# A change to a kernel

A Trainium2 kernel in raw Bass. Each change is traced through the code before it is run; then its result is given, and at the end why.

## The inputs

From the reference program:

~~~python
kernel_name = 'mk_seq_preln_d1_jaxref_r4_07a966'
~~~

The reference program's inputs, by name, type and shape:

~~~text
L0_attn_x: float32 [4, 512, 512]
L0_attn_Wq: float32 [512, 512]
L0_attn_bq: float32 [512]
L0_attn_Bq: float32 [16, 512]
L0_attn_Aq: float32 [512, 16]
L0_attn_Wk: float32 [512, 512]
L0_attn_bk: float32 [512]
L0_attn_Bk: float32 [16, 512]
L0_attn_Ak: float32 [512, 16]
L0_attn_Wv: float32 [512, 512]
L0_attn_bv: float32 [512]
L0_attn_Bv: float32 [16, 512]
L0_attn_Av: float32 [512, 16]
L0_attn_Wo: float32 [512, 512]
L0_attn_bo: float32 [512]
L0_attn_Bo: float32 [16, 512]
L0_attn_Ao: float32 [512, 16]
L0_ffn_w_gate: float32 [512, 2048]
L0_ffn_w_up: float32 [512, 2048]
L0_ffn_w_down: float32 [2048, 512]
~~~

## The kernel

This version passes the check below. Parts that the changes do not touch are left out, as marked.

~~~python
from contextlib import ExitStack
import concourse.bass as bass
import concourse.mybir as mybir
P = 128
F32 = mybir.dt.float32
F32R = mybir.dt.float32r
BF16 = mybir.dt.bfloat16
ALU = mybir.AluOpType
ACT = mybir.ActivationFunctionType
AX = mybir.AxisListType
BATCHES, L, D = 4, 512, 512
HEADS, HD, RANK = 16, 32, 16
FF = 2048
KT = D // P
TT = L // P
KK = L // P
GH = P // HD
GROUPS = HEADS // GH
NT = BATCHES * TT
J = 4
SB = FF // (J * P)
LORA = 8.0 / RANK
SCALE = HD ** -0.5
EPS = 1e-5
STACK = 3 * HD
UNITS = KK * GH
LAST = BATCHES - 1
PJ_LN, PJ_V, PJ_O = TT, TT, TT
AT_LN = 0
AT_Q0 = AT_LN + PJ_LN
AT_V = AT_Q0 + 2
AT_Q1 = AT_V + PJ_V
AT_Q = (AT_Q0, AT_Q1, AT_Q1 + 2)
PJ_START = AT_Q1 + 4
PJ_BODY = 2 * GROUPS + PJ_LN + PJ_V + PJ_O
STACK_DMAS = 16 * 3 * GH
M_AFTER = [0, 0] + [1] * 12 + [2, 2]
LN_AFTER = {9: 2, 11: 3}
STATS_AFTER, NORMALISE_AFTER = (8, 5), (14, 8)
def pj_use(what, slot=0):
    if what in ("q", "k"):
        return (0, 6, 8, 10)[slot] + (what == "k")
    return {"ln": 2, "v": 12, "o": 16}[what]
def block_kernel(nc, x, wqkvo, lora_b, lora_a, bias_cols, bo_rows, w_gu, w_down, out):
    x2_dram = nc.dram_tensor("x2_dram", [NT, P, D], F32, kind="Internal").ap()
    x2_flat = x2_dram.rearrange("t p d -> (t p d)")
    x_rows = x.rearrange("p t d -> p (t d)")
    w_gu_rows = w_gu.rearrange("p s j a n -> p (s j a n)")
    w_down_rows = w_down.rearrange("p s j d -> p (s j d)")
    start = -(-nc.sbuf_base // 64) * 64
    with ExitStack() as ctx:
        def sb(name, at_kb, shape, dt=F32):
            return nc.alloc_sbuf_tensor_at(name, [P] + shape, dt, offset=start + int(at_kb * 1024))
        def sem(name):
            return ctx.enter_context(nc.semaphore(name))
        w_hi = [sb(f"w_hi_{n}", 16 * i, [KT, D], F32R) for i, n in enumerate("qkvo")]
        w_lo = [sb(f"w_lo_{n}", 16 * i + 8, [KT, D], F32R) for i, n in enumerate("qkvo")]
        w_raw = [sb(f"w_raw_{n}", 16 * i + 8, [KT, D]) for i, n in enumerate("qkvo")]
        xnT_hi = sb("xnT_hi", 64, [KT, L], F32R)
        xnT_lo = sb("xnT_lo", 72, [KT, L], F32R)
        qk_parts = sb("qk_parts", 80, [4, L], F32R)
        Q_HI, Q_LO, K_LO, K_HI = range(4)
        qk_parts1 = sb("qk_parts1", 128, [4, L], F32R)
        x_in = sb("x_in", 88, [2, D])
        x_res = sb("x_res", 92, [2, D])
        probs = sb("probs", 96, [2, GH, L])
        oT_hi = sb("oT_hi", 96, [GROUPS, L], F32R)
        oT_lo = sb("oT_lo", 104, [GROUPS, L], F32R)
        x_first = sb("x_first", 96, [TT, D])
        p_sum = sb("p_sum", 112, [GH, L])
        v_sb = sb("v_sb", 120, [KK, D])
        o_raw = sb("o_raw", 128, [GROUPS, L])
        recip = sb("recip", 136, [L])
        bo_sb = sb("bo_sb", 138, [D])
        stacks = [sb(f"stack{g}", 140 + 16 * g, [2, GH, L], F32R) for g in range(GROUPS)]
        lora_stack = sb("lora_stack", 172, [2, 4, D], F32R)
        lora_raw = sb("lora_raw", 188, [2, 4, D])
        ident = sb("ident", 204, [P])
        row_max = sb("row_max", 204.5, [P], F32R)
        stats = sb("stats", 205, [4, 6])
        mv = sb("mv", 205.25, [TT, 2])
        rstd = sb("rstd", 205.5, [TT])
        neg_half = sb("neg_half", 205.75, [TT])
        var_eps = sb("var_eps", 206, [TT])
        neg_max = sb("neg_max", 206.25, [2, UNITS])
        bias = sb("bias", 206.5, [3, KT])
        ones = sb("ones", 206.75, [HD])
        gu_hi = sb("gu_hi", 0, [J, 2, KT * P], F32R)
        gu_lo = sb("gu_lo", 16, [J, 2, KT * P], F32R)
        gu_raw = sb("gu_raw", 16, [J, 2, KT * P])
        dn_hi = sb("dn_hi", 32, [J, D], F32R)
        dn_lo = sb("dn_lo", 40, [J, D], F32R)
        dn_raw = sb("dn_raw", 40, [J, D])
        h = sb("h", 48, [J, L])
        h_abs = sb("h_abs", 56, [J, L])
        y = sb("y", 64, [NT, D])
        hT_hi = sb("hT_hi", 96, [J, L], F32R)
        hT_lo = sb("hT_lo", 104, [J, L], F32R)
        silu = sb("silu", 112, [2, L])
        pair_max = sb("pair_max", 116, [2, L])
        pair_min = sb("pair_min", 120, [2, L])
        first_wins = sb("first_wins", 124, [2, L], BF16)
        both_01 = sb("both_01", 126, [L], BF16)
        both_23 = sb("both_23", 127, [L], BF16)
        tilt = sb("tilt", 130, [L], BF16)
        wins_up = sb("wins_up", 126, [2, L], BF16)
        wins_down = sb("wins_down", 128, [2, L], BF16)
        xn2 = sb("xn2", 132, [TT, D])
        xn2T_hi = sb("xn2T_hi", 140, [KT, NT * P], F32R)
        xn2T_lo = sb("xn2T_lo", 172, [KT, NT * P], F32R)
        banks = [ctx.enter_context(nc.psum_tensor(f"bank{i}", [P, 512], F32)) for i in range(8)]
        ps_s, ps_m, ps_pj, ps_o, ps_sum = banks[0:2], banks[2:4], banks[4:6], banks[6], banks[7]
# ... lines 113 to 121 left out
        stats_step, var_ready, rstd_ready = sem("stats_step"), sem("var_ready"), sem("rstd_ready")
        w_hi_done, w_lo_done = [[sem(f"w_{part}_done_{n}") for n in "qkvo"] for part in ("hi", "lo")]
        x_in_loaded = [sem(f"x_in_loaded{i}") for i in range(2)]
        xn_ready = sem("xn_ready")
        pj_ready, pj_done = sem("pj_ready"), sem("pj_done")
        xnT_hi_done, qk_hi_done = sem("xnT_hi_done"), sem("qk_hi_done")
        stack_loaded = [sem(f"stack_loaded{g}") for g in range(GROUPS)]
        row_loaded = sem("row_loaded")
        m_ready, m_done = sem("m_ready"), sem("m_done")
        maxT_ready, maxT_done = sem("maxT_ready"), sem("maxT_done")
        s_ready, exp_done = sem("s_ready"), sem("exp_done")
        pv_done, psum_added = sem("pv_done"), sem("psum_added")
        sum_ready, recip_done, o_raw_done = sem("sum_ready"), sem("recip_done"), sem("o_raw_done")
        oT_hi_done, oT_lo_done = sem("oT_hi_done"), sem("oT_lo_done")
        x_res_loaded = [sem(f"x_res_loaded{i}") for i in range(2)]
        x_res_ready = sem("x_res_ready")
        x2_stored = [sem(f"x2_stored{i}") for i in range(2)]
        gu_loaded = [sem(f"gu_loaded{j}") for j in range(J)]
        dn_loaded = sem("dn_loaded")
        ffw_hi, ffw_lo = sem("ffw_hi"), sem("ffw_lo")
        x2_back = [sem(f"x2_back{c}") for c in range(BATCHES)]
        stats2_step, var2_ready, rstd2_ready = sem("stats2_step"), sem("var2_ready"), sem("rstd2_ready")
        xn2_ready, xn2T_ready = sem("xn2_ready"), sem("xn2T_ready")
        xn2T_hi_done, xn2T_done = sem("xn2T_hi_done"), sem("xn2T_done")
        gate_ready, up_ready = sem("gate_ready"), sem("up_ready")
        silu_done, h_ready, abs_done = sem("silu_done"), sem("h_ready"), sem("abs_done")
        mask_step, h_kept = sem("mask_step"), sem("h_kept")
        hT_hi_done, hT_lo_done = sem("hT_hi_done"), sem("hT_lo_done")
        down_ready, y_done = sem("down_ready"), sem("y_done")
        out_stored = sem("out_stored")
        def per_batch(body, eng, loop):
            body(0, True, False)
            with loop(1, LAST) as b:
                body(b, False, False)
            body(LAST, False, True)
        def per_block(step, loop):
            step(0, True, False)
            with loop(1, SB - 1) as s:
                step(s, False, False)
            step(SB - 1, False, True)
# ... lines 162 to 169 left out
        def next_group(slot, b):
            return (slot + 1, b) if slot < GROUPS - 1 else (0, b + 1)
        def pj(b, what, slot=0, t=0):
            n = pj_use(what, slot)
            if isinstance(b, int) and b == LAST and what == "o":
                n = 2
            return PJ_START + PJ_BODY * b + n + t, (n + t) % 2
        block = ctx.enter_context(nc.Block())
        @block.sync
        def _(sp):
# ... lines 180 to 185 left out
            for m in range(4):
                sp.dma_start(w_raw[m][:], wqkvo[m]).then_inc(w_loaded[m], 16)
                if m == 0:
                    sp.dma_start(bias[:], bias_cols).then_inc(bias_loaded, 16)
            sp.dma_start(bo_sb[:], bo_rows).then_inc(bo_loaded, 16)
            def held(value):
                return value if isinstance(value, int) else sp.snap(value)
            def stack(g, split, parts=qk_parts):
                sp.wait_ge(pj_done, split)
                for j in range(GH):
                    for row, (of_q, of_k) in enumerate(((Q_HI, K_HI), (Q_HI, K_LO), (Q_LO, K_HI))):
                        sp.dma_start(stacks[g][row * HD:(row + 1) * HD, :, j, :].bitcast(F32),
                                     parts[j * HD:(j + 1) * HD, of_q:of_k + 1:of_k - of_q, :].bitcast(F32))\
                          .then_inc(stack_loaded[g], 16)
            def load_x_in(b, t, transposed):
                at = held(((b + 1) * TT + t) * D)
                sp.wait_ge(pj_ready, transposed)
                sp.dma_start(x_in[:, t % 2, :], x_rows[:, bass.ds(at, D)]).then_inc(x_in_loaded[t % 2], 16)
            for g in range(3):
                if g == 1:
                    for t in range(2):
                        load_x_in(0, t, AT_LN + TT)
                stack(g, AT_Q[g] + 2, qk_parts1 if g == 1 else qk_parts)
            def body(b, first, last):
                for slot in range(GROUPS):
                    if not last and slot == 0:
                        for t in range(2 if first else 0, TT):
                            load_x_in(b, t, held(pj(b, "ln", 0, t - 2)[0] + 1) if t >= 2 else
                                      held(pj(b - 1, "ln", 0, t + 2)[0] + 1))
                    if slot == 0 or not last:
                        stack((slot + 3) % GROUPS, held(pj(b, "k", slot)[0] + 1))
                    if last and slot == 1:
                        sp.wait_ge(pj_ready, pj(b, "k", 0)[0] + 1)
                        for j in range(J):
                            sp.dma_start(gu_raw[:, j], w_gu[:, 0, j]).then_inc(gu_loaded[j], 16)
                        sp.dma_start(dn_raw[:], w_down[:, 0]).then_inc(dn_loaded, 16)
                        sp.wait_ge(stack_loaded[3], STACK_DMAS * BATCHES)
                        for c in range(BATCHES - 1):
                            if c == BATCHES - 2:
                                for i in range(2):
                                    sp.wait_ge(x2_stored[i], 16 * 2 * (BATCHES - 1))
                            sp.dma_start(y[:, c * TT:(c + 1) * TT, :],
                                         x2_dram[c * TT:(c + 1) * TT].rearrange("t p d -> p t d")).then_inc(x2_back[c], 16)
                for t in range(TT):
                    if t < 2:
                        at, stored = held((b * TT + t) * D), held(32 * b)
                        if not first:
                            sp.wait_ge(x2_stored[t], stored)
                        sp.dma_start(x_res[:, t, :], x_rows[:, bass.ds(at, D)]).then_inc(x_res_loaded[t], 16)
                for t in range(TT):
                    computed, at = held(pj(b, "o", 0, t)[0] + 1), held((b * TT + t) * P * D)
                    sp.wait_ge(pj_done, computed)
                    sp.dma_start(x2_flat[bass.ds(at, P * D)].rearrange("(p d) -> p d", p=P),
                                 x_res[:, t % 2, :]).then_inc(x2_stored[t % 2], 16)
                    if t < 2:
                        at, stored = held((b * TT + t + 2) * D), held(32 * b + 16)
                        sp.wait_ge(x2_stored[t], stored)
                        sp.dma_start(x_res[:, t, :], x_rows[:, bass.ds(at, D)]).then_inc(x_res_loaded[t], 16)
            per_batch(body, sp, sp.Fori)
            for i in range(2):
                sp.wait_ge(x2_stored[i], 32 * BATCHES)
            sp.dma_start(y[:, LAST * TT:, :], x2_dram[LAST * TT:].rearrange("t p d -> p t d")).then_inc(x2_back[LAST], 16)
            def block_step(s, first, last):
                if not first:
                    done, at = held(16 * s), held(s * J * D)
                    sp.wait_ge(down_ready, done)
                    sp.dma_start(dn_raw[:].rearrange("p j d -> p (j d)"), w_down_rows[:, bass.ds(at, J * D)]).then_inc(dn_loaded, 16)
                if not last:
                    for j in range(J):
                        done, at = held(16 * s + 12 + j + 1), held(((s + 1) * J + j) * 2 * KT * P)
                        sp.wait_ge(up_ready, done)
                        sp.dma_start(gu_raw[:, j].rearrange("p a n -> p (a n)"), w_gu_rows[:, bass.ds(at, 2 * KT * P)]).then_inc(gu_loaded[j], 16)
            per_block(block_step, sp.Fori)
            for c in range(BATCHES):
                sp.wait_ge(y_done, NT * (SB - 1) + TT * (c + 1))
                sp.dma_start(out[:, c * TT:(c + 1) * TT, :], y[:, c * TT:(c + 1) * TT, :]).then_inc(out_stored, 16)
            sp.wait_ge(out_stored, 16 * BATCHES)
        @block.tensor
        def _(pe):
            def three(dst, a_hi, a_lo, b_hi, b_lo, first, last):
                nc.tensor.matmul(dst, a_hi, b_hi, start=first, stop=False)
                nc.tensor.matmul(dst, a_hi, b_lo, start=False, stop=False)
                return nc.tensor.matmul(dst, a_lo, b_hi, start=False, stop=last)
            def pj_free(use):
                if not isinstance(use, int) or use >= 2:
                    pe.wait_ge(pj_done, use - 1)
            def project_q(m, g, use, bank, tiles=range(KT)):
                if 0 in tiles:
                    pj_free(use)
# ... lines 275 to 277 left out
                if KT - 1 in tiles:
                    last.then_inc(pj_ready, 1)
            def project_v(t, use, bank):
                pj_free(use)
                for c in range(KT):
                    last = three(ps_pj[bank][:], xnT_hi[:, c, t * P:(t + 1) * P], xnT_lo[:, c, t * P:(t + 1) * P],
                                 w_hi[2][:, c, :], w_lo[2][:, c, :], c == 0, c == KT - 1)
                last.then_inc(pj_ready, 1)
            def transpose_x(t, use, bank):
                pj_free(use)
                for c in range(KT):
                    last = nc.tensor.transpose(ps_pj[bank][:, c * P:(c + 1) * P], x_in[:, t % 2, c * P:(c + 1) * P], ident[:])
                last.then_inc(pj_ready, 1)
            def maxima_tile(g, u, n):
                j, t = u // TT, u % TT
                if not isinstance(n, int) or n >= 2:
                    pe.wait_ge(m_done, n - 1)
                nc.tensor.matmul(ps_m[u % 2][:], stacks[g][0:STACK, 0, j, t * P:(t + 1) * P], stacks[g][0:STACK, 1, j, :],
                                 start=True, stop=True).then_inc(m_ready, 1)
# ... lines 297 to 301 left out
            def neg_max_of(group):
                return neg_max[:, GPAR[0], :]
            GPAR = [0]
# ... lines 305 to 318 left out
            lora(range(6, 10))
            pe.wait_ge(pj_done, AT_LN + TT)
            pe.wait_ge(w_lo_done[0], KT)
            project_q(0, 0, AT_Q[0], AT_Q[0] % 2)
# ... lines 323 to 340 left out
            def body(b, first, last):
                for slot in range(GROUPS):
                    group = GROUPS * b + slot
                    nslot, nb = next_group(slot, b)
                    maxima = not (last and slot == GROUPS - 1)
                    m_next = 0
                    pe.wait_ge(row_loaded, 16 * (group + 1))
                    for u in range(UNITS):
                        kt, j = u // GH, u % GH
                        n = UNITS * group + u
                        if not (first and slot == 0 and u < 2):
                            pe.wait_ge(exp_done, n - 1)
                        s = nc.tensor.matmul(ps_s[u % 2][:], stacks[slot][0:STACK + 1, 1, j, kt * P:(kt + 1) * P],
                                             stacks[slot][0:STACK + 1, 0, j, :], start=True, stop=True)
                        s.then_inc(s_ready, 1)
                        if slot == 1 and not last and u in LN_AFTER:
                            t = LN_AFTER[u]
                            pe.wait_ge(xn_ready, TT * (b + 1) + t + 1)
                            transpose_x(t, *pj(b, "ln", 0, t))
                        if maxima:
                            for _ in range(M_AFTER[u]):
                                if m_next == 0:
                                    pe.wait_ge(stack_loaded[nslot], STACK_DMAS * (nb + 1))
                                maxima_tile(nslot, m_next, UNITS * (group + 1) + m_next)
                                m_next += 1
                        if u in (5, 9, 13):
                            weigh(b, slot, group, (u - 5) // GH)
                    project = slot == 0 or not last
                    if project:
                        if slot == 1:
                            pe.wait_ge(pj_done, pj(b, "ln", 0, TT - 1)[0] + 1)
                        project_q(0, (slot + 3) % GROUPS, *pj(b, "q", slot), range(0, 1))
                    if maxima:
                        GPAR[0] = (slot + 1) % 2
                        transpose_max(group + 1)
                    weigh(b, slot, group, KK - 1)
                    if maxima:
                        pe.wait_ge(maxT_done, group + 2)
                    else:
                        pe.wait_ge(recip_done, group)
                    pe.wait_ge(psum_added, 2 * GH * (group + 1))
                    for j in range(GH):
                        nc.tensor.matmul(ps_sum[j * HD:(j + 1) * HD, :], ones[:], p_sum[:, j, :], start=True, stop=False)
# ... lines 384 to 399 left out
                for t in range(TT):
                    o_use, bank = pj(b, "o", 0, t)
                    pj_free(o_use)
                    for g in range(GROUPS):
                        last_mm = three(ps_pj[bank][:], oT_hi[:, g, t * P:(t + 1) * P], oT_lo[:, g, t * P:(t + 1) * P],
                                        w_hi[3][:, g, :], w_lo[3][:, g, :], g == 0, g == GROUPS - 1)
                    last_mm.then_inc(pj_ready, 1)
            def weigh(b, slot, group, kt):
                pe.wait_ge(exp_done, UNITS * group + GH * (kt + 1))
                if kt == 0:
                    if not isinstance(group, int) or group >= 1:
                        pe.wait_ge(o_raw_done, group)
                    if slot == 0:
                        v_at = AT_V + TT - 1 if isinstance(b, int) and b == 0 else pj(b - 1, "v", 0, TT - 1)[0]
                        pe.wait_ge(pj_done, v_at + 1)
                for j in range(GH):
                    head = slot * GH + j
                    mm = nc.tensor.matmul(ps_o[j * HD:(j + 1) * HD, :], v_sb[:, kt, head * HD:(head + 1) * HD],
                                          probs[:, kt % 2, j, :], start=kt == 0, stop=kt == KK - 1)
                mm.then_inc(pv_done, 1)
# ... lines 420 to 443 left out
            def block_step(s, first, last):
                for c in range(BATCHES):
                    q = BATCHES * s + c
                    if first:
                        pe.wait_ge(xn2T_done, TT * (c + 1))
                    for j in range(J):
                        n = J * q + j
                        if c == 0:
                            pe.wait_ge(ffw_lo, 5 * s + j + 1)
                        for part, (dst, freed, ready) in enumerate(((ps_gate, silu_done, gate_ready), (ps_up, h_ready, up_ready))):
                            if not first or n >= 2:
                                pe.wait_ge(freed, n - 1)
                            for k in range(KT):
                                mm = three(dst[j % 2][:], gu_hi[:, j, part, k * P:(k + 1) * P], gu_lo[:, j, part, k * P:(k + 1) * P],
                                           xn2T_hi[:, k, c * L:(c + 1) * L], xn2T_lo[:, k, c * L:(c + 1) * L],
                                           k == 0, k == KT - 1)
                            mm.then_inc(ready, 1)
                        if first and j == 1 and c < BATCHES - 1:
                            transpose_xn2(c + 1)
                    if first and c >= 1:
                        pe.wait_ge(xn2T_done, min(TT * (c + 2), NT))
                    if c:
                        down(q - 1, s, c - 1)
                    elif not first:
                        down(q - 1, s - 1, BATCHES - 1)
# ... lines 469 to 471 left out
        def _(pool):
            nc.gpsimd.memset(ident[:], 0.0).then_inc(ident_zeroed, 1)
            nc.gpsimd.memset(lora_raw[0:STACK, 1], 0.0).then_inc(lora_zeroed[1], 1)
            pool.wait_ge(lora_zeroed[1], 1)
            nc.gpsimd.memset(neg_half[:], -0.5).then_inc(consts_ready, 1)
            nc.gpsimd.memset(ones[:], 1.0).then_inc(consts_ready, 1)
            pool.wait_ge(ident_zeroed, 1)
            nc.gpsimd.affine_select(out=ident[:], in_=ident[:], compare_op=ALU.not_equal, fill=1.0, base=0,
                                    pattern=[[-1, P]], channel_multiplier=1).then_inc(consts_ready, 1)
            def inverse_deviation(n, at):
                pool.wait_ge(var_ready, n + 1)
                nc.gpsimd.tensor_tensor(rstd[:, at], var_eps[:, at], neg_half[:, at], ALU.pow).then_inc(rstd_ready, 1)
            def weight_lo(m):
                for c in range(KT):
                    pool.wait_ge(w_hi_done[m], c + 1)
                    nc.gpsimd.tensor_tensor(w_lo[m][:, c], w_raw[m][:, c], w_hi[m][:, c].bitcast(F32), ALU.subtract)\
                      .then_inc(w_lo_done[m], 1)
            for g in range(GROUPS):
                pool.wait_ge(consts_ready, 3 + g)
                nc.gpsimd.memset(stacks[g][STACK:STACK + 1, 1, :, :].bitcast(F32), 1.0).then_inc(consts_ready, 1)
            pool.wait_ge(consts_ready, 3 + GROUPS)
            inverse_deviation(0, slice(0, TT))
            pool.wait_ge(rstd_ready, 1)
            split_lora_lo(pool, nc.gpsimd, 1)
            pool.wait_ge(lora_lo[1], 2)
            weight_lo(0)
            weight_lo(2)
            weight_lo(3)
            def body(b, first, last):
                for slot in range(GROUPS):
                    group = GROUPS * b + slot
                    for kt in range(1, KK - 1):
                        if slot < 2 and not last and kt == 2 - slot:
                            inverse_deviation(2 * b + slot + 1, slice(2 * slot, 2 * slot + 2))
                        for j in range(GH):
                            pool.wait_ge(exp_done, UNITS * group + GH * kt + j + 1)
                            if kt == 1:
                                if not isinstance(group, int) or group >= 1:
                                    pool.wait_ge(sum_ready, group)
                                a = probs[:, 0, j, :]
                            else:
                                pool.wait_ge(psum_added, 2 * GH * group + GH * (kt - 2) + j + 1)
                                a = p_sum[:, j, :]
                            nc.gpsimd.tensor_tensor(p_sum[:, j, :], a, probs[:, kt % 2, j, :], ALU.add).then_inc(psum_added, 1)
                if first:
                    pool.wait_ge(bo_loaded, 16)
                for t in range(TT):
                    pool.wait_ge(x_res_loaded[t % 2], 32 * b + 16 * (t // 2 + 1))
                    nc.gpsimd.tensor_tensor(x_res[:, t % 2, :], x_res[:, t % 2, :], bo_sb[:], ALU.add).then_inc(x_res_ready, 1)
            per_batch(body, pool, pool.Fori)
            def split_gu(s, j):
                pool.wait_ge(ffw_hi, 5 * s + j + 1)
                nc.gpsimd.tensor_tensor(gu_lo[:, j], gu_raw[:, j], gu_hi[:, j].bitcast(F32), ALU.subtract).then_inc(ffw_lo, 1)
            def split_dn(s):
                pool.wait_ge(ffw_hi, 5 * s + 5)
                nc.gpsimd.tensor_tensor(dn_lo[:], dn_raw[:], dn_hi[:].bitcast(F32), ALU.subtract).then_inc(ffw_lo, 1)
            def pow2(c):
                pool.wait_ge(var2_ready, c + 1)
                nc.gpsimd.tensor_tensor(rstd[:, 0:TT], var_eps[:, 0:TT], neg_half[:, 0:TT], ALU.pow).then_inc(rstd2_ready, 1)
            for j in range(J):
                split_gu(0, j)
# ... lines 533 to 536 left out
            def block_step(s, first, last):
                if not first:
                    split_dn(s)
                if not last:
                    for j in range(J):
                        split_gu(s + 1, j)
            per_block(block_step, pool.Fori)
        @block.scalar
        def _(act):
            def hi_of(dst, src, bias_col=None):
                if bias_col is None:
                    return nc.scalar.activation(dst, src, ACT.Copy)
                return nc.scalar.activation(dst, src, ACT.Identity, bias=bias_col)
            def xnT_part(t, use, bank):
                act.wait_ge(pj_ready, use + 1)
                hi_of(xnT_hi[:, :, t * P:(t + 1) * P],
                      ps_pj[bank][:].rearrange("p (c n) -> p c n", c=KT)).then_inc(xnT_hi_done, 1)
            def qk_part(m, g, use, bank, parts=qk_parts):
                act.wait_ge(pj_ready, use + 1)
                hi_of(parts[:, (Q_HI, K_HI)[m], :], ps_pj[bank][:], bias[:, m, g:g + 1]).then_inc(qk_hi_done, 1)
            def max_row(slot, group):
                act.wait_ge(maxT_ready, group + 1)
# ... lines 559 to 564 left out
            def weight_hi(m):
                for c in range(KT):
                    act.wait_ge(lora_done, KT * m + c + 1)
                    hi_of(w_hi[m][:, c], w_raw[m][:, c]).then_inc(w_hi_done[m], 1)
# ... lines 569 to 587 left out
            def body(b, first, last):
                for slot in range(GROUPS):
                    group = GROUPS * b + slot
                    nslot, nb = next_group(slot, b)
                    maxima = not (last and slot == GROUPS - 1)
                    for u in range(UNITS):
                        kt, j = u // GH, u % GH
                        n = UNITS * group + u
                        act.wait_ge(s_ready, n + 1)
                        if not (first and slot == 0 and kt < 2):
                            if j == 0:
                                act.wait_ge(pv_done, KK * group + kt - 1)
                            if kt == 1:
                                if j == 0:
                                    act.wait_ge(sum_ready, group)
                            else:
                                act.wait_ge(psum_added, 2 * GH * group + (j + 1 if kt else j + 1 - GH))
                        nc.scalar.activation(probs[:, kt % 2, j, :], ps_s[u % 2][:], ACT.Exp, scale=SCALE).then_inc(exp_done, 1)
                        if slot == 1 and not last and u in LN_AFTER:
                            xnT_part(LN_AFTER[u], *pj(b, "ln", 0, LN_AFTER[u]))
                    if maxima:
                        max_row(nslot, group + 1)
                    if slot == 0 or not last:
                        prev = (slot + 2) % GROUPS
                        act.wait_ge(stack_loaded[prev], STACK_DMAS * (b + (1 if slot < 2 else 2)))
                        qk_part(0, (slot + 3) % GROUPS, *pj(b, "q", slot))
                        qk_part(1, (slot + 3) % GROUPS, *pj(b, "k", slot))
                    if slot == 0 and not last:
                        for t in range(2):
                            xnT_part(t, *pj(b, "ln", 0, t))
                    if last and slot == 2:
                        ffn_weights(0)
                act.wait_ge(o_raw_done, GROUPS * (b + 1))
                for g in range(GROUPS):
                    hi_of(oT_hi[:, g, :], o_raw[:, g, :], bias[:, 2, g:g + 1]).then_inc(oT_hi_done, 1)
            def gu_hi_part(s, j):
                act.wait_ge(gu_loaded[j], 16 * (s + 1))
                hi_of(gu_hi[:, j], gu_raw[:, j]).then_inc(ffw_hi, 1)
            def dn_hi_part(s):
                act.wait_ge(dn_loaded, 16 * (s + 1))
                hi_of(dn_hi[:], dn_raw[:]).then_inc(ffw_hi, 1)
            def ffn_weights(s):
                for j in range(J):
                    gu_hi_part(s, j)
                dn_hi_part(s)
# ... lines 633 to 639 left out
            def block_step(s, first, last):
                for c in range(BATCHES):
                    q = BATCHES * s + c
                    def gate(j):
                        n = J * q + j
                        act.wait_ge(gate_ready, n + 1)
                        if not first or n >= 2:
                            act.wait_ge(h_ready, n - 1)
                        nc.scalar.activation(silu[:, j % 2, :], ps_gate[j % 2][:], ACT.Silu).then_inc(silu_done, 1)
                    def size(j):
                        act.wait_ge(h_ready, J * q + j + 1)
                        if not first or c >= 1:
                            act.wait_ge(mask_step, 10 * (q - 1) + 3)
                        nc.scalar.activation(h_abs[:, j, :], h[:, j, :], ACT.Abs).then_inc(abs_done, 1)
                    gate(0)
                    gate(1)
                    if c == 1 and not first:
                        dn_hi_part(s)
                    size(0)
                    if first and c < BATCHES - 1:
                        xn2T_part(c + 1)
                    gate(2)
                    size(1)
                    gate(3)
                    size(2)
                    if c == BATCHES - 1 and not last:
                        gu_hi_part(s + 1, 0)
                        gu_hi_part(s + 1, 1)
                    size(3)
                    if c == BATCHES - 1 and not last:
                        gu_hi_part(s + 1, 2)
                        gu_hi_part(s + 1, 3)
                    if not first or c >= 1:
                        act.wait_ge(down_ready, TT * q)
                    act.wait_ge(h_kept, J * (q + 1))
                    hi_of(hT_hi[:], h[:]).then_inc(hT_hi_done, 1)
            per_block(block_step, act.Fori)
        @block.vector
        def _(dve):
            def statistics(src, step, var_sem, loaded, count, tiles=range(TT), arrived=16):
                n = len(tiles)
                dve.wait_ge(loaded, arrived)
                for t in tiles:
                    nc.vector.bn_stats(stats[:, t, :], src(t)).then_inc(step, 1)
                for i, t in enumerate(tiles):
                    dve.wait_ge(step, count + i + 1)
                    nc.vector.bn_aggr(mv[:, t, :], stats[:, t, :]).then_inc(step, 1)
                dve.wait_ge(step, count + 2 * n)
                at = slice(tiles[0], tiles[0] + n)
                nc.vector.tensor_scalar(var_eps[:, at], mv[:, at, 1], EPS, None, ALU.add).then_inc(var_sem, 1)
            def normalise(dst, src, mean, r):
                return nc.vector.tensor_scalar(dst, src, mean, r, ALU.subtract, ALU.mult)
            def xnT_part(t, use, bank, n):
                dve.wait_ge(xnT_hi_done, n + 1)
                nc.vector.tensor_tensor(xnT_lo[:, :, t * P:(t + 1) * P],
                                        ps_pj[bank][:].rearrange("p (c n) -> p c n", c=KT),
                                        xnT_hi[:, :, t * P:(t + 1) * P].bitcast(F32), ALU.subtract).then_inc(pj_done, 1)
            def qk_part(m, g, bank, n, parts=qk_parts):
                dve.wait_ge(qk_hi_done, n + 1)
                nc.vector.scalar_tensor_tensor(parts[:, (Q_LO, K_LO)[m], :], ps_pj[bank][:], bias[:, m, g:g + 1],
                                               parts[:, (Q_HI, K_HI)[m], :].bitcast(F32), ALU.add, ALU.subtract).then_inc(pj_done, 1)
            def v_part(t, use, bank):
                dve.wait_ge(pj_ready, use + 1)
                nc.vector.tensor_copy(v_sb[:, t, :], ps_pj[bank][:]).then_inc(pj_done, 1)
            def reduce(u, n, par):
                dve.wait_ge(m_ready, n + 1)
                nc.vector.tensor_reduce(neg_max[:, par, u:u + 1], ps_m[u % 2][:], AX.X, ALU.max, negate=True).then_inc(m_done, 1)
            def lora_part(m):
                dve.wait_ge(w_loaded[m], 16)
                for c in range(KT):
                    n = KT * m + c
                    dve.wait_ge(lora_ready, n + 1)
                    nc.vector.scalar_tensor_tensor(w_raw[m][:, c, :], ps_lora[n % len(ps_lora)][:], LORA, w_raw[m][:, c, :],
                                                   ALU.mult, ALU.add).then_inc(lora_done, 1)
            nc.vector.memset(lora_raw[0:STACK, 0], 0.0).then_inc(lora_zeroed[0], 1)
            statistics(lambda t: x_first[:, t, :], stats_step, var_ready, x_first_loaded, 0)
            split_lora_lo(dve, nc.vector, 0)
            lora_part(0)
            dve.wait_ge(rstd_ready, 1)
            for t in range(2):
                normalise(x_in[:, t, :], x_first[:, t, :], mv[:, t, 0:1], rstd[:, t:t + 1]).then_inc(xn_ready, 1)
            for t in range(TT):
                xnT_part(t, AT_LN + t, (AT_LN + t) % 2, t)
                if t < 2:
                    normalise(x_in[:, t, :], x_first[:, t + 2, :], mv[:, t + 2, 0:1], rstd[:, t + 2:t + 3]).then_inc(xn_ready, 1)
            lora_part(1)
            for c in range(KT):
# ... lines 727 to 741 left out
            qk_part(0, 2, AT_Q[2] % 2, 4)
            qk_part(1, 2, (AT_Q[2] + 1) % 2, 5)
            def body(b, first, last):
                for slot in range(GROUPS):
                    group = GROUPS * b + slot
                    maxima = not (last and slot == GROUPS - 1)
                    m_next = 0
                    for u in range(UNITS):
                        if slot == 1 and not last and u in LN_AFTER:
                            t = LN_AFTER[u]
                            ln_use, bank = pj(b, "ln", 0, t)
                            xnT_part(t, ln_use, bank, TT * (b + 1) + t)
                        if slot < 2 and not last and u == STATS_AFTER[slot]:
                            next_statistics(b, slot)
                        if slot < 2 and not last and u == NORMALISE_AFTER[slot]:
                            next_normalise(b, slot)
                        if maxima:
                            for _ in range(M_AFTER[u]):
                                reduce(m_next, UNITS * (group + 1) + m_next, (slot + 1) % 2)
                                m_next += 1
                    dve.wait_ge(sum_ready, group + 1)
                    nc.vector.reciprocal(recip[:], ps_sum[:]).then_inc(recip_done, 1)
                    dve.wait_ge(recip_done, group + 1)
                    if slot == 0 and not first:
                        dve.wait_ge(oT_hi_done, GROUPS * b)
                    nc.vector.tensor_tensor(o_raw[:, slot, :], ps_o[:], recip[:], ALU.mult).then_inc(o_raw_done, 1)
                    if slot == 0 or not last:
                        for m, what in enumerate("qk"):
                            qk_part(m, (slot + 3) % GROUPS, pj(b, what, slot)[1], 6 + 8 * b + 2 * slot + m)
                    if slot == 0 and not last:
                        for t in range(2):
                            xnT_part(t, *pj(b, "ln", 0, t), TT * (b + 1) + t)
                for g in range(GROUPS):
                    if not last and g < 3:
                        v_part(g, *pj(b, "v", 0, g))
                    dve.wait_ge(oT_hi_done, GROUPS * b + g + 1)
                    nc.vector.scalar_tensor_tensor(oT_lo[:, g, :], o_raw[:, g, :], bias[:, 2, g:g + 1],
                                                   oT_hi[:, g, :].bitcast(F32), ALU.add, ALU.subtract).then_inc(oT_lo_done, 1)
                if not last:
                    v_part(3, *pj(b, "v", 0, 3))
                for t in range(TT):
                    o_use, bank = pj(b, "o", 0, t)
                    dve.wait_ge(pj_ready, o_use + 1)
                    dve.wait_ge(x_res_ready, TT * b + t + 1)
                    nc.vector.tensor_tensor(x_res[:, t % 2, :], ps_pj[bank][:], x_res[:, t % 2, :], ALU.add).then_inc(pj_done, 1)
            def next_statistics(b, pair):
                dve.wait_ge(x_in_loaded[1], 32 * b + 16 * (pair + 1))
                statistics(lambda t: x_in[:, t % 2, :], stats_step, var_ready, x_in_loaded[0], 2 * TT * (b + 1) + TT * pair,
                           range(2 * pair, 2 * pair + 2), 32 * b + 16 * (pair + 1))
            def next_normalise(b, pair):
                dve.wait_ge(rstd_ready, 2 * b + pair + 2)
                for t in range(2 * pair, 2 * pair + 2):
                    normalise(x_in[:, t % 2, :], x_in[:, t % 2, :], mv[:, t, 0:1], rstd[:, t:t + 1]).then_inc(xn_ready, 1)
            per_batch(body, dve, dve.Fori)
            def norm2(c):
                statistics(lambda t: y[:, c * TT + t, :], stats2_step, var2_ready, x2_back[c], 2 * TT * c)
                dve.wait_ge(rstd2_ready, c + 1)
                for t in range(TT):
                    if c:
                        dve.wait_ge(xn2T_ready, TT * (c - 1) + t + 1)
                    normalise(xn2[:, t, :], y[:, c * TT + t, :], mv[:, t, 0:1], rstd[:, t:t + 1]).then_inc(xn2_ready, 1)
            def xn2T_part(c):
                for t in range(TT):
                    dve.wait_ge(xn2T_hi_done, TT * c + t + 1)
                    at = slice(c * L + t * P, c * L + (t + 1) * P)
                    nc.vector.tensor_tensor(xn2T_lo[:, :, at], ps_y[t][:].rearrange("p (c n) -> p c n", c=KT),
                                            xn2T_hi[:, :, at].bitcast(F32), ALU.subtract).then_inc(xn2T_done, 1)
            norm2(0)
            xn2T_part(0)
            def add_down(q, c):
                for t in range(TT):
                    dve.wait_ge(down_ready, TT * q + t + 1)
                    nc.vector.tensor_tensor(y[:, c * TT + t, :], ps_y[t][:], y[:, c * TT + t, :], ALU.add).then_inc(y_done, 1)
            def block_step(s, first, last):
                for c in range(BATCHES):
                    q = BATCHES * s + c
                    if first and c < BATCHES - 1:
                        norm2(c + 1)
                    for j in range(J):
                        n = J * q + j
                        dve.wait_ge(up_ready, n + 1)
                        dve.wait_ge(silu_done, n + 1)
                        if j == 0 and not (first and c == 0):
                            dve.wait_ge(hT_hi_done, q)
                            dve.wait_ge(hT_lo_done, q)
                        nc.vector.tensor_tensor(h[:, j, :], ps_up[j % 2][:], silu[:, j % 2, :], ALU.mult).then_inc(h_ready, 1)
                        if first and j == 1 and c < BATCHES - 1:
                            xn2T_part(c + 1)
                    step = 10 * q
                    dve.wait_ge(abs_done, J * (q + 1))
                    nc.vector.tensor_tensor(pair_max[:], h_abs[:, 0:J:2, :], h_abs[:, 1:J:2, :], ALU.max).then_inc(mask_step, 1)
                    nc.vector.tensor_tensor(pair_min[:], h_abs[:, 0:J:2, :], h_abs[:, 1:J:2, :], ALU.min).then_inc(mask_step, 1)
                    nc.vector.tensor_tensor(first_wins[:], h_abs[:, 0:J:2, :], h_abs[:, 1:J:2, :], ALU.is_ge).then_inc(mask_step, 1)
                    dve.wait_ge(mask_step, step + 2)
                    nc.vector.tensor_tensor(both_01[:], pair_min[:, 0, :], pair_max[:, 1, :], ALU.is_ge).then_inc(mask_step, 1)
                    nc.vector.tensor_tensor(both_23[:], pair_min[:, 1, :], pair_max[:, 0, :], ALU.is_gt).then_inc(mask_step, 1)
                    dve.wait_ge(mask_step, step + 5)
                    nc.vector.tensor_tensor(tilt[:], both_01[:], both_23[:], ALU.subtract).then_inc(mask_step, 1)
                    dve.wait_ge(mask_step, step + 6)
                    for i in range(2):
                        nc.vector.tensor_tensor(wins_up[:, i, :], first_wins[:, i, :], tilt[:], ALU.add).then_inc(mask_step, 1)
                        nc.vector.tensor_tensor(wins_down[:, i, :], first_wins[:, i, :], tilt[:], ALU.subtract).then_inc(mask_step, 1)
                    dve.wait_ge(mask_step, step + 10)
                    kept = ((wins_up, 0, ALU.is_ge, 1.0), (wins_down, 0, ALU.is_le, 0.0),
                            (wins_down, 1, ALU.is_ge, 1.0), (wins_up, 1, ALU.is_le, 0.0))
                    for j, (wins, i, op, bound) in enumerate(kept):
                        nc.vector.scalar_tensor_tensor(h[:, j, :], wins[:, i, :], bound, h[:, j, :], op, ALU.mult).then_inc(h_kept, 1)
                    dve.wait_ge(hT_hi_done, q + 1)
                    nc.vector.tensor_tensor(hT_lo[:], h[:], hT_hi[:].bitcast(F32), ALU.subtract).then_inc(hT_lo_done, 1)
                    if c:
                        add_down(q - 1, c - 1)
                    elif not first:
                        add_down(q - 1, BATCHES - 1)
            per_block(block_step, dve.Fori)
            add_down(NT - 1, BATCHES - 1)
def kernel(**inputs):
# ... lines 858 to 875 left out
    args = [nc.dram_tensor(k, v.shape, mybir.dt.from_np(v.dtype), kind="ExternalInput").ap() for k, v in arrays.items()]
    out = nc.dram_tensor("x_out", (P, NT, D), F32, kind="ExternalOutput").ap()
# ... lines 878 to 882 left out
~~~

## The check

Each version is built for the chip and then run in the instruction-level simulator with its race detector on. The run must end, and the outputs must be finite and agree with the reference within bounds. A version can fail by a data race, a semaphore race, a deadlock, NaN or inf, wrong values, a read of memory that it has not written, or a refusal by the build. The simulator fills memory that was never written with NaN and refuses most reads of bytes that still belong to an earlier tile.

## Change 1, to the kernel above

~~~diff
--- before.py
+++ after.py
@@ -34,7 +34,7 @@
 PJ_START = AT_Q1 + 4
 PJ_BODY = 2 * GROUPS + PJ_LN + PJ_V + PJ_O
 STACK_DMAS = 16 * 3 * GH
-M_AFTER = [0, 0] + [1] * 12 + [2, 2]
+M_AFTER = [0] + [1] * 14 + [2]
 LN_AFTER = {9: 2, 11: 3}
 STATS_AFTER, NORMALISE_AFTER = (8, 5), (14, 8)
 def pj_use(what, slot=0):
@@ -62,7 +62,7 @@
         Q_HI, Q_LO, K_LO, K_HI = range(4)
         qk_parts1 = sb("qk_parts1", 128, [4, L], F32R)
         x_in = sb("x_in", 88, [2, D])
-        x_res = sb("x_res", 92, [2, D])
+        x_res = sb("x_res", 88, [TT, D])
         probs = sb("probs", 96, [2, GH, L])
         oT_hi = sb("oT_hi", 96, [GROUPS, L], F32R)
         oT_lo = sb("oT_lo", 104, [GROUPS, L], F32R)
@@ -133,13 +133,13 @@
         pv_done, psum_added = sem("pv_done"), sem("psum_added")
         sum_ready, recip_done, o_raw_done = sem("sum_ready"), sem("recip_done"), sem("o_raw_done")
         oT_hi_done, oT_lo_done = sem("oT_hi_done"), sem("oT_lo_done")
-        x_res_loaded = [sem(f"x_res_loaded{i}") for i in range(2)]
+        x_res_loaded = sem("x_res_loaded")
         x_res_ready = sem("x_res_ready")
         x2_stored = [sem(f"x2_stored{i}") for i in range(2)]
         gu_loaded = [sem(f"gu_loaded{j}") for j in range(J)]
         dn_loaded = sem("dn_loaded")
         ffw_hi, ffw_lo = sem("ffw_hi"), sem("ffw_lo")
-        x2_back = [sem(f"x2_back{c}") for c in range(BATCHES)]
+        x2_back = [sem(f"x2_back{c}") for c in range(LAST)]
         stats2_step, var2_ready, rstd2_ready = sem("stats2_step"), sem("var2_ready"), sem("rstd2_ready")
         xn2_ready, xn2T_ready = sem("xn2_ready"), sem("xn2T_ready")
         xn2T_hi_done, xn2T_done = sem("xn2T_hi_done"), sem("xn2T_done")
@@ -209,9 +209,19 @@
             def body(b, first, last):
                 for slot in range(GROUPS):
                     if not last and slot == 0:
+                        if not first:
+                            sp.wait_ge(x2_stored[0], held(16 * b))
                         for t in range(2 if first else 0, TT):
                             load_x_in(b, t, held(pj(b, "ln", 0, t - 2)[0] + 1) if t >= 2 else
                                       held(pj(b - 1, "ln", 0, t + 2)[0] + 1))
+                    if slot == (0 if last else 3):
+                        transposed = held(pj(b - last, "ln", 0, TT - 1)[0] + 1)
+                        at, stored = held(b * TT * D), held(16 * b)
+                        sp.wait_ge(pj_ready, transposed)
+                        if not first:
+                            for i in range(2):
+                                sp.wait_ge(x2_stored[i], stored)
+                        sp.dma_start(x_res[:].rearrange("p t d -> p (t d)"), x_rows[:, bass.ds(at, TT * D)]).then_inc(x_res_loaded, 16)
                     if slot == 0 or not last:
                         stack((slot + 3) % GROUPS, held(pj(b, "k", slot)[0] + 1))
                     if last and slot == 1:
@@ -221,30 +231,15 @@
                         sp.dma_start(dn_raw[:], w_down[:, 0]).then_inc(dn_loaded, 16)
                         sp.wait_ge(stack_loaded[3], STACK_DMAS * BATCHES)
                         for c in range(BATCHES - 1):
-                            if c == BATCHES - 2:
-                                for i in range(2):
-                                    sp.wait_ge(x2_stored[i], 16 * 2 * (BATCHES - 1))
                             sp.dma_start(y[:, c * TT:(c + 1) * TT, :],
                                          x2_dram[c * TT:(c + 1) * TT].rearrange("t p d -> p t d")).then_inc(x2_back[c], 16)
-                for t in range(TT):
-                    if t < 2:
-                        at, stored = held((b * TT + t) * D), held(32 * b)
-                        if not first:
-                            sp.wait_ge(x2_stored[t], stored)
-                        sp.dma_start(x_res[:, t, :], x_rows[:, bass.ds(at, D)]).then_inc(x_res_loaded[t], 16)
-                for t in range(TT):
-                    computed, at = held(pj(b, "o", 0, t)[0] + 1), held((b * TT + t) * P * D)
-                    sp.wait_ge(pj_done, computed)
-                    sp.dma_start(x2_flat[bass.ds(at, P * D)].rearrange("(p d) -> p d", p=P),
-                                 x_res[:, t % 2, :]).then_inc(x2_stored[t % 2], 16)
-                    if t < 2:
-                        at, stored = held((b * TT + t + 2) * D), held(32 * b + 16)
-                        sp.wait_ge(x2_stored[t], stored)
-                        sp.dma_start(x_res[:, t, :], x_rows[:, bass.ds(at, D)]).then_inc(x_res_loaded[t], 16)
+                if not last:
+                    for i in range(2):
+                        computed, at = held(pj(b, "o", 0, 2 * i + 1)[0] + 1), held((b * TT + 2 * i) * P * D)
+                        sp.wait_ge(pj_done, computed)
+                        sp.dma_start(x2_flat[bass.ds(at, 2 * P * D)].rearrange("(t p d) -> p t d", t=2, p=P),
+                                     x_res[:, 2 * i:2 * i + 2, :]).then_inc(x2_stored[i], 16)
             per_batch(body, sp, sp.Fori)
-            for i in range(2):
-                sp.wait_ge(x2_stored[i], 32 * BATCHES)
-            sp.dma_start(y[:, LAST * TT:, :], x2_dram[LAST * TT:].rearrange("t p d -> p t d")).then_inc(x2_back[LAST], 16)
             def block_step(s, first, last):
                 if not first:
                     done, at = held(16 * s), held(s * J * D)
@@ -353,6 +348,8 @@
                         s = nc.tensor.matmul(ps_s[u % 2][:], stacks[slot][0:STACK + 1, 1, j, kt * P:(kt + 1) * P],
                                              stacks[slot][0:STACK + 1, 0, j, :], start=True, stop=True)
                         s.then_inc(s_ready, 1)
+                        if u in (6, 10, 14):
+                            weigh(b, slot, group, (u - 6) // GH)
                         if slot == 1 and not last and u in LN_AFTER:
                             t = LN_AFTER[u]
                             pe.wait_ge(xn_ready, TT * (b + 1) + t + 1)
@@ -363,8 +360,6 @@
                                     pe.wait_ge(stack_loaded[nslot], STACK_DMAS * (nb + 1))
                                 maxima_tile(nslot, m_next, UNITS * (group + 1) + m_next)
                                 m_next += 1
-                        if u in (5, 9, 13):
-                            weigh(b, slot, group, (u - 5) // GH)
                     project = slot == 0 or not last
                     if project:
                         if slot == 1:
@@ -515,9 +510,9 @@
                             nc.gpsimd.tensor_tensor(p_sum[:, j, :], a, probs[:, kt % 2, j, :], ALU.add).then_inc(psum_added, 1)
                 if first:
                     pool.wait_ge(bo_loaded, 16)
+                pool.wait_ge(x_res_loaded, 16 * (b + 1))
                 for t in range(TT):
-                    pool.wait_ge(x_res_loaded[t % 2], 32 * b + 16 * (t // 2 + 1))
-                    nc.gpsimd.tensor_tensor(x_res[:, t % 2, :], x_res[:, t % 2, :], bo_sb[:], ALU.add).then_inc(x_res_ready, 1)
+                    nc.gpsimd.tensor_tensor(x_res[:, t, :], x_res[:, t, :], bo_sb[:], ALU.add).then_inc(x_res_ready, 1)
             per_batch(body, pool, pool.Fori)
             def split_gu(s, j):
                 pool.wait_ge(ffw_hi, 5 * s + j + 1)
@@ -783,7 +778,7 @@
                     o_use, bank = pj(b, "o", 0, t)
                     dve.wait_ge(pj_ready, o_use + 1)
                     dve.wait_ge(x_res_ready, TT * b + t + 1)
-                    nc.vector.tensor_tensor(x_res[:, t % 2, :], ps_pj[bank][:], x_res[:, t % 2, :], ALU.add).then_inc(pj_done, 1)
+                    nc.vector.tensor_tensor(x_res[:, t, :], ps_pj[bank][:], x_res[:, t, :], ALU.add).then_inc(pj_done, 1)
             def next_statistics(b, pair):
                 dve.wait_ge(x_in_loaded[1], 32 * b + 16 * (pair + 1))
                 statistics(lambda t: x_in[:, t % 2, :], stats_step, var_ready, x_in_loaded[0], 2 * TT * (b + 1) + TT * pair,
@@ -794,7 +789,9 @@
                     normalise(x_in[:, t % 2, :], x_in[:, t % 2, :], mv[:, t, 0:1], rstd[:, t:t + 1]).then_inc(xn_ready, 1)
             per_batch(body, dve, dve.Fori)
             def norm2(c):
-                statistics(lambda t: y[:, c * TT + t, :], stats2_step, var2_ready, x2_back[c], 2 * TT * c)
+                statistics(lambda t: y[:, c * TT + t, :], stats2_step, var2_ready,
+                           x2_back[c] if c < LAST else pj_done, 2 * TT * c,
+                           arrived=16 if c < LAST else pj(LAST, "o", 0, TT - 1)[0] + 1)
                 dve.wait_ge(rstd2_ready, c + 1)
                 for t in range(TT):
                     if c:
~~~

### Trace

1. The diff, hunk by hunk.
 - `M_AFTER`: new per-`u` counts for maxima tiles on PE and reduces on DVE (`ps_m`, `neg_max`, `m_ready`, `m_done`).
 - `x_res`: from 92 KB `[2, D]` to 88 KB `[TT, D]`.
 - Semaphores: `x_res_loaded` becomes one; `x2_back` shrinks to three.
 - SP body: new `x2_stored[0]` wait before `load_x_in`; one whole `x_res` load at slot 3 (slot 0 in the last batch); the `x2_stored` wait before y chunk 2 goes; two paired stores, none for the last batch; the final reload of y goes.
 - PE: `weigh` moves from u = 5, 9, 13 to 6, 10, 14, ahead of the transposes and maxima.
 - Pool: one `x_res_loaded` wait, index `t`. DVE: index `t`; `norm2(LAST)` waits on `pj_done`.

2. `M_AFTER`. Old sum: 12 + 4 = 16. New sum: 14 + 2 = 16, length 16. Tile m is issued at u = m + 1 for m = 0..13, and tiles 14 and 15 at u = 15. PE and DVE both read the list, so counts agree. `maxima_tile` waits `m_done >= n - 1`, so tile m needs reduce m-2. At u = 1 the first tile waits `stack_loaded[nslot]`; slot 0 needs stack 1, issued in slot 2 of the previous batch or the prologue; slot 2 needs stack 3, issued in slot 0. None depends on the current group's later work.

3. Could the new tiles form a cycle with the layer norm in slot 1? DVE runs statistics at u = 5 after reduces 0..3, which need PE only through u = 4. Pool then does `inverse_deviation` before its kt = 1 adds. DVE normalises at u = 8, after reduces through m = 6 (PE u = 7). PE u = 9 waits `xn_ready`, already reachable. ACT follows exp 9 with `xnT_part(2)`; DVE u = 9 waits on it, then reduces m = 8. PE tile 10 at u = 11 needs reduce 8, and the t = 3 transpose precedes that tile and needs `xn_ready` for t = 3, from the normalise at u = 8, and `pj_done` through ln t = 1. Tile 12 at u = 13 needs reduce 10, behind `xnT_part(3)`, fed by the u = 11 transpose. Every wait points backwards. In slot 0, statistics at u = 8 and normalise at u = 14 likewise need only earlier tiles.

4. `weigh`. ACT at kt = 2, j = 0 waits `pv_done >= KK * group + 1`, the kt = 0 weigh, now at PE u = 6. PE waits `exp_done >= n - 1`, so u = 6 needs exps through 4, and the weigh needs exps 0..3. Exp 8 is first demanded by PE u = 10, after the weigh at u = 6. Exp 12 needs the kt = 1 weigh at u = 10 and is first demanded at u = 14. Next group's exp 0 needs the kt = 2 weigh at u = 14, and its exp 4 the kt = 3 weigh after the loop. `ps_o` still waits `o_raw_done`, and the kt order 0, 1, 2, 3 keeps `start` and `stop` right. The `probs` and `v_sb` waits sit inside `weigh` and move with it.

5. Bytes of the new `x_res`: 4 × 512 × 4 = 8 KiB, 88..96 KB. `x_in` is 88..92, so `x_res[:, 0:2]` lies on it. `probs` starts at 96, untouched. `y` is 64 + 2·tile KB, so `y[:, 12 + t]` is at 88 + 2t, exactly `x_res[:, t]`. Two aliases need order.

6. Does the `x_res` load overwrite live `x_in`? Batch b, slot 3, waits `pj_ready` at ln t = 3 plus 1. For b = 0 that is PJ_START + 6; the fourth transpose is use PJ_START + 5 and PE increments in use order. Those transposes follow the normalise through `xn_ready`, so DVE accesses are covered too. The last batch loads at slot 0 with `b - last` = 2: the transposes of batch 3's x, done in body 2. For a middle trip, `b - False` is b. These increments are on the transposes themselves, completions as the Trainium skill's PSUM page requires.

7. Does the next `x_in` load overwrite live `x_res`? Body 1 slot 0 waits `x2_stored[0] >= 16`, the store of tiles 0 and 1 of batch 0. Those two tiles are all that `x_in` covers. Loads t = 2, 3 follow on the same queue after that wait. Body 0 has no prior `x_res`. The wait is reachable: body 0's store waits `pj_done` from its `o` additions, and those need the slot 3 load already queued. No cycle.

8. Semaphore counts. `x_res_loaded`: one DMA per batch, Pool waits 16(b+1): 16, 32, 48, 64. The next load is issued only after `x2_stored[i] >= 16 * b` for both i, which follows Pool's wait through `x_res_ready`, `pj_done` and the stores. So two loads never share the count, the mixing warned of on the DMA page of the Trainium skill. `x2_stored[i]`: one store per batch, 16, 32, 48; the slot 3 wait precedes the next store. No mixed increments.

9. Data flow in `x_res`: load, Pool add of `bo_sb` for each t, `x_res_ready` at TT·b + t + 1, DVE add of the bank, `pj_done`, store. Store i waits `pj(b, "o", 0, 2 * i + 1)[0] + 1`, covering tiles 2i and 2i+1 (uses 16..19). The destination `"(t p d) -> p t d"` with t = 2 gives [128, 2, 512], like the source, at (4b + 2i)·P·D. The load is [128, 2048] on both sides from column 4b·512.

10. The removed wait before y chunk 2: can `x2_dram` be read early? SP in the last body already waited `x2_stored[i] >= 48` for both i at slot 0, and 16 × 3 = 48 is every store. That precedes all three reloads at slot 1 on the same engine. Chunk 2 lands on 80..88, `qk_parts`; `stack_loaded[3]` at its full count remains, and chunks 0 and 1 over `xnT` keep the `pj_ready` wait. No reload touches 88..96.

11. The last batch in place. The last batch is not stored and `y[:, 12:16]` is not reloaded. Who writes those bytes? The DVE adds into `x_res[:, t]` in the last body, at the same addresses by step 5. `norm2(3)` passes `arrived = pj(LAST, "o", 0, 3)[0] + 1` = PJ_START + 3·PJ_BODY + 6. The last body has q, k as uses 0, 1 and `o` as 2..5, so the sixth increment is the final add. `bn_stats` therefore waits for completion, which the VectorE page of the Trainium skill demands of a same-engine read after write. `x2_back[c]` is indexed only for c = 0..2 in printed code.

12. Operands: Pool and DVE keep their SBUF/PSUM kinds; GpSimd touches only SBUF, and DVE reads one PSUM input. SBUF total does not grow, since 88..96 was already covered by `y`. Left-out parts (`transpose_max`, `transpose_xn2`, `project_q`, ACT `xn2T_part`) are not in the diff; nothing in the printed lines makes them depend on the removed reload.

13. Weighing. No fault was found in counts, aliases or waits. The riskiest new access is the next `x_in` load over `x_res[:, 0:2]`, closed by `sp.wait_ge(x2_stored[0], held(16 * b))`; next is `norm2(LAST)` on in-place rows, closed by `arrived=` on `pj_done`. The forecast is that the version passes.

Verdict before the run: it passes the check (chance of passing: 90 in 100).

### Result

The version read memory that it had not written, or went out of bounds.

~~~text
RuntimeError: Attempt to read data for sbuf tensor y_100 (id: 57) accessed memory that's potentially conflicting with
  - x_res_66 (line 53, 
~~~

## Trying a fix

The message, cut after `(line 53,`, says that a read through `y` met bytes that still belong to `x_res`. `y` starts at 64 KB with 2 KB per row, so `y[:, 12:16]` is 88..96 KB, the whole new `x_res`. In the last batch DVE adds into `x_res[:, t, :]`. Change 1 removed the DMA that then wrote `y[:, LAST * TT:, :]`, so the first read in `norm2(LAST)`, `bn_stats` of `y[:, 12, :]`, finds no write through `y`. The wait on `pj_done` orders the accesses but does not change the owner. A repair must make the final addition write through `y` in the last batch. Doing it there also serves the normalise, `add_down` and the output DMA, and keeps the reload away. Earlier batches must keep writing `x_res` for their stores.

~~~diff
--- before.py
+++ after.py
@@ -779,5 +779,6 @@
                     dve.wait_ge(pj_ready, o_use + 1)
                     dve.wait_ge(x_res_ready, TT * b + t + 1)
-                    nc.vector.tensor_tensor(x_res[:, t, :], ps_pj[bank][:], x_res[:, t, :], ALU.add).then_inc(pj_done, 1)
+                    total = y[:, LAST * TT + t, :] if last else x_res[:, t, :]
+                    nc.vector.tensor_tensor(total, ps_pj[bank][:], x_res[:, t, :], ALU.add).then_inc(pj_done, 1)
             def next_statistics(b, pair):
                 dve.wait_ge(x_in_loaded[1], 32 * b + 16 * (pair + 1))
~~~

Each last-batch addition reads `x_res[:, t, :]` and writes the same addresses as `y[:, 12 + t, :]`, so later reads through `y` find its own bytes. `weight_lo` already writes `w_lo` over `w_raw` this way, piece by piece. Rows do not overlap, and no count or size changes. `norm2(LAST)` still waits for the fourth addition. The remaining risk is a fault in the moved loads or the feed-forward part that the stop hid; passing is likely. Chance of passing: 88 in 100.

The patched version passed the check.

The run confirms that writing the last batch's sums through `y` removes the refused read, and that no fault hidden behind it fails the check; the patched version was not run on a chip. The patch only quiets the check: the additions still write the same bytes, with the same waits and counts as before, and only the tensor named as their destination differs. The try says that a repair must write through `y`; by the stated rule, reading these rows through `x_res` until the first `add_down` writes them through `y` would be another way, which was not run. It gives up no part of change 1: the last batch is still neither stored nor reloaded. The printed code shows no other place to mend.

## Why change 1 failed

The rule that decides the case comes from the stated check, which "refuses most reads of bytes that still belong to an earlier tile": a read that it checks so, as `bn_stats` of `y` here, has to use the tensor through which its bytes were last written. Before the change, the reload `sp.dma_start(y[:, LAST * TT:, :], ...)` wrote these rows through `y` ahead of `norm2(LAST)`, so their owner was right when they were read. By the code, a chip should read the right bytes in the failing version too, since the addresses coincide and the wait on `pj_done` covers the last addition.

On a chip. Only the checker objects to this; by the code and the pages no harm to the result on a chip follows (not run).

The trace in hindsight. Step 11 went wrong. It asked "Who writes those bytes?" and answered that "The DVE adds into `x_res[:, t]` in the last body, at the same addresses by step 5." It took equal addresses and a completion wait as enough. The two separate `sb(...)` calls and the removed reload could have shown the fault by reading alone. Step 5 had the alias and asked only about order; step 13 then called this access closed by `arrived=`.

The order and the numbers hold: `o` uses 2 to 5 in the last batch give PJ_START + 3·PJ_BODY + 6, the wait that the patched version keeps. The counts in steps 8 and 10 are right too.

To carry over. When a change leaves bytes to be written through one tensor and read through another that overlaps it, for instance by deleting the transfer that filled the second, check that the reader uses the same allocation as the writer. Equal addresses and a correct wait do not satisfy this simulator's ownership check.
